# A change to a kernel

A Trainium2 kernel in raw Bass for eight cores. Each change is traced through the code before it is run; then its result is given, and at the end why.

## The inputs

From the reference program:

~~~python
kernel_name = 'mk_macaron_d2_jaxref_r8_9ea596'
~~~

The reference program's inputs, by name, type and shape, before any split over the cores:

~~~text
L0_attn_x: float32 [32, 256, 128]
L0_attn_w_qkv: float32 [384, 128]
L0_attn_w_proj: float32 [128, 128]
L0_attn_b_proj: float32 [128]
L0_ffn_W_r: float32 [128, 128]
L0_ffn_W_k: float32 [128, 128]
L0_ffn_W_v: float32 [128, 128]
L0_ffn_mu_r: float32 [128]
L0_ffn_mu_k: float32 [128]
L1_attn_W_qkv: float32 [128, 3072]
L1_attn_b_qkv: float32 [3072]
L1_attn_W_out: float32 [1024, 128]
L1_attn_b_out: float32 [128]
L1_ffn_weight: float32 [128, 128]
L1_ffn_alpha: float32 [1]
L1_ffn_bias: float32 [128]
~~~

## The kernel

This version passes the check below. Parts that the changes do not touch are left out, as marked.

~~~python
from contextlib import ExitStack
import numpy as np
import concourse.bass as bass
import concourse.mybir as mybir
from concourse.bass_utils import run_bass_kernel_spmd
F32 = mybir.dt.float32
F32R = mybir.dt.float32r
ALU = mybir.AluOpType
ACT = mybir.ActivationFunctionType
AX_X = mybir.AxisListType.X
CORES = 8
BATCH, S, C = 32, 256, 128
NB = BATCH // CORES
P = 128
J = S // P
H, D = 16, 64
HD = H * D
# ... lines 18 to 20 left out
PG = PAIRS // G
VW = 96
ATTN0_SCALE = float(1.0 / np.sqrt(8.0).astype(np.float32))
# ... lines 24 to 38 stand in the diff
    if value > 0:
        eng.wait_ge(sem, value)
class Pair:
# ... lines 42 to 50 left out
def macaron_kernel(nc, x_in, w_qkv0, w_proj0, b_proj0, W_r, W_k, W_v, mu_r, mu_k,
                   W_qkv1, b_qkv1, W_out1, b_out1, w_tern, alpha, bias_tern, pos_t, x_out):
    ctx = ExitStack()
    with ctx:
        def sb(name, shape, dt=F32):
            return ctx.enter_context(nc.sbuf_tensor(name, shape, dt))
        def sem(name):
            return ctx.enter_context(nc.semaphore(name))
        def sems(prefix, names):
            return {n: sem(f"{prefix}_{n}") for n in names.split()}
        x = sb("x", [P, NB, J, C])
        ident, ones = sb("ident", [P, P]), sb("ones", [P, P])
        stats = sb("stats", [P, NB, J, 6])
        moments = sb("moments", [P, NB, J, 2])
        var_eps, rstd = sb("var_eps", [P, NB, J]), sb("rstd", [P, NB, J])
        minus_half = sb("minus_half", [P, J])
        w_raw = sb("w_raw", [P, 8, P])
        FR, FK, FV, WQ, WK, WV, WP, TW = range(8)
        wT = sb("wT", [P, 8, P])
        wr_prev, wk_prev = sb("wr_prev", [P, P]), sb("wk_prev", [P, P])
        w_A = sb("w_A", [P, P])
        mu_rows = sb("mu_rows", [2, P])
        mu = sb("mu", [P, 4])
        bqkv_rows = sb("bqkv_rows", [3 * PAIRS, P])
# ... lines 75 to 81 stand in the diff
        work = sb("work", [P, NB, WORK])
# ... lines 83 to 90 stand in the diff
        wout = sb("wout", [P, PAIRS, C])
        bqkv = sb("bqkv", [P, 3, PAIRS])
        bqk = bqkv[:, 0:2]
# ... lines 94 to 104 left out
        outputs = sb("outputs", [P, 4 * HD])
# ... lines 106 to 108 left out
        banks = [ctx.enter_context(nc.psum_tensor(f"bank{i}", [P, 512], F32)) for i in range(8)]
        def halves(b, w=C):
            return banks[b][:, 0:J * w].rearrange("p (j c) -> p j c", j=J)
        def two(ap):
            return ap.rearrange("p (j c) -> p j c", j=J)
# ... lines 114 to 122 left out
        x_flat = x[:, :, :, :].rearrange("p b j c -> p b (j c)")
        N_CONSTS = 4
        MU_BANK, FR_BANK, FKV_BANK, ATTN0_BANK, TERN_BANK, BQKV_BANK = 2, 6, 3, 3, 3, 3
# ... lines 126 to 165 left out
        def setup_pe(pe):
# ... lines 167 to 171 left out
            for i, k in enumerate((FK, FV)):
                mm = pe.transpose(banks[FKV_BANK][:, i * P:(i + 1) * P], w_raw[:, k, :], ident[:, :])
# ... lines 174 to 176 left out
        def zeros_act(act):
            act.wait_ge(u["consts_ready"], N_CONSTS)
            act.activation(q_rest[:, 1].rearrange("p i (h c) -> p (i h) c", c=P),
                           ones[:, :].unsqueeze(1).to_broadcast([P, PAIRS * J, P]), ACT.Copy,
                           scale=0.0).then_inc(u["attn1_zeroed"], 1)
        def setup_dve(dve):
# ... lines 183 to 187 left out
            for out, share in ((wT[:, FR, :], mu[:, 0:1]), (wr_prev[:, :], mu[:, 2:3])):
                dve.tensor_scalar(out, banks[FR_BANK][:, 0:P], share, None, ALU.mult).then_inc(u["ffn_w_ready"], 1)
        def setup_act(act):
            act.wait_ge(u["mu_ready"], 3)
            act.wait_ge(u["ffn_wT_ready"], 2)
            for out, share in ((wT[:, FK, :], mu[:, 1:2]), (wk_prev[:, :], mu[:, 3:4])):
                act.activation(out, banks[FKV_BANK][:, 0:P], ACT.Copy, scale=share).then_inc(u["ffn_w_ready"], 1)
            act.activation(wT[:, FV, :], banks[FKV_BANK][:, P:2 * P], ACT.Copy, scale=0.25).then_inc(u["ffn_w_ready"], 1)
        N_FFN_W = 5
        def attn0_w_pe(pe):
            pe.wait_ge(u["attn0_w_loaded"], 16 * 2)
            pe.wait_ge(u["ffn_w_ready"], N_FFN_W)
            pe.matmul(banks[ATTN0_BANK][:, 0:P], w_raw[:, WQ, :], w_raw[:, WK, :], start=True, stop=True)
# ... lines 201 to 210 stand in the diff
        def attn0_w_act(act):
            at = banks[ATTN0_BANK]
            act.wait_ge(u["attn0_wT_ready"], 1)
            act.activation(w_A[:, :], at[:, 0:P], ACT.Copy, scale=ATTN0_SCALE).then_inc(u["attn0_w_ready"], 1)
            act.copy(wT[:, WV:WP + 1, :].rearrange("p k c -> p (k c)"), at[:, P:3 * P]).then_inc(u["attn0_w_ready"], 1)
        def tern_abs_dve(dve):
            dve.wait_ge(u["tern_w_loaded"], 16 * 2)
            dve.tensor_reduce(tern[:, 0:1], w_raw[:, TW, :], AX_X, ALU.add,
                              apply_absolute_value=True).then_inc(u["tern_abs"], 1)
        def tern_w_dve(dve):
            at = banks[TERN_BANK]
            count = [0]
            def chained(ins):
                count[0] += 1
# ... lines 225 to 238 stand in the diff
        PIECE = 512
        PIECES = 3 * HD // PIECE
# ... lines 241 to 246 left out
        def w1_hi_act(i):
            def run(act):
                cols, (hi, _) = w1_piece(i)
                act.wait_ge(u["attn1_w_loaded"], 16)
                act.copy(hi, w1_raw[:, cols]).then_inc(u["w1_hi"], 1)
            return run
        def w1_lo(i):
            def run(eng):
                cols, (hi, lo) = w1_piece(i)
                eng.wait_ge(u["w1_hi"], i + 1)
                eng.tensor_tensor(lo, w1_raw[:, cols], hi.bitcast(F32), ALU.subtract).then_inc(u["w1_lo"], 1)
            return run
        def v_ones_pool(pool):
            pool.memset(v1[:, :, :, D:VW], 1.0).then_inc(u["v_ones"], 1)
        def bqkv_pe(pe):
            pe.wait_ge(u["tern_w_ready"], 1)
            pe.wait_ge(u["attn1_b_loaded"], 16 * 4)
            pe.transpose(banks[BQKV_BANK][:, 0:3 * PAIRS], bqkv_rows[:, :],
                         ident[0:3 * PAIRS, 0:3 * PAIRS]).then_inc(u["bqkv_T_ready"], 1)
        def bqkv_act(act):
            act.wait_ge(u["bqkv_T_ready"], 1)
            act.copy(bqkv[:, :, :].rearrange("p z i -> p (z i)"),
                     banks[BQKV_BANK][:, 0:3 * PAIRS]).then_inc(u["bqk_ready"], 1)
        def bv_rows_pe(pe):
            pe.wait_ge(u["bqk_ready"], 1)
            for i in range(PAIRS):
                mm = pe.matmul(banks[BQKV_BANK][:, P:2 * P], bqkv[:, 2, i:i + 1].to_broadcast([P, P]), wout[:, i, :],
                               start=(i == 0), stop=(i == PAIRS - 1))
            mm.then_inc(u["bv_rows_ready"], 1)
        def bout_dve(dve):
            dve.wait_ge(u["bias_loaded"], 16 * 3)
            dve.wait_ge(u["bv_rows_ready"], 1)
# ... lines 279 to 287 stand in the diff
        def ln_moments(dve, q, s):
            for j in range(J):
                dve.wait_ge(q["stats"], J * s + j + 1)
                dve.bn_aggr(moments[:, s, j, :], stats[:, s, j, :]).then_inc(q["moments"], 1)
        def ln_deviation(pool, q, s):
            pool.wait_ge(q["moments"], J * (s + 1))
            pool.tensor_scalar(var_eps[:, s, :], moments[:, s, :, 1], EPS, None, ALU.add).then_inc(q["var_ready"], 1)
            pool.wait_ge(q["var_ready"], s + 1)
            pool.tensor_tensor(rstd[:, s, :], var_eps[:, s, :], minus_half[:, :], ALU.pow).then_inc(q["rstd"], 1)
        def ln_normalise(dve, q, s):
            dve.wait_ge(q["rstd"], s + 1)
            for j in range(J):
# ... lines 300 to 306 stand in the diff
            for j in range(J):
                pe.wait_ge(q["xn_ready"], J * s + j + 1)
                mm = pe.transpose(out[:, j, :], xn[:, s, j, :], ident[:, :])
            mm.then_inc(q["t_ready"], 1)
        CHAIN_BANKS = ([(0, 1)] * 5, [(4, 6)] * 5, [(7, 7)] * 5, [(5, 5)] * AWAY + [(7, 7)] * (5 - AWAY))
        def bank_a(s, at):
            return banks[CHAIN_BANKS[s][at][0]][:, 0:S]
        def bank_b(s, at):
            return banks[CHAIN_BANKS[s][at][1]][:, S:2 * S]
        def shared(s, at):
            return CHAIN_BANKS[s][at][0] == CHAIN_BANKS[s][at][1]
        def enter_banks(pe, s, at):
            if s == 3 and at == AWAY:
# ... lines 320 to 331 stand in the diff
                    turn_tokens(eng, q, s, two(bank_a(s, at)))
                elif step == "keys":
# ... lines 334 to 337 left out
                    eng.matmul(bank_a(s, at), wk_prev[:, :], xT[:, s, 0:S], start=False, stop=True).then_inc(q["k_ready"], 1)
                elif step == "gates":
                    if shared(s, at):
                        eng.wait_ge(q["relu_ready"], s + 1)
                    for j in range(J):
                        eng.matmul(two(bank_b(s, at))[:, j, :], xT[:, s, 1 + j::J], wT[:, FR, :], start=True, stop=False)
                        mm = eng.matmul(two(bank_b(s, at))[:, j, :], xT[:, s, j:S:J], wr_prev[:, :], start=False, stop=True)
                    mm.then_inc(q["r_ready"], 1)
                elif step == "values":
                    eng.wait_ge(q["kact_ready"], s + 1)
                    for j in range(J):
                        mm = eng.matmul(two(bank_a(s, at))[:, j, :], kact[:, s, j::J], wT[:, FV, :], start=True, stop=True)
# ... lines 350 to 365 left out
            def dve(eng, step, s):
# ... lines 367 to 380 left out
                elif step == "branch":
                    eng.wait_ge(q["gate_ready"], s + 1)
                    eng.wait_ge(q["kv_ready"], s + 1)
                    eng.scalar_tensor_tensor(out=branch[:, s, :], in0=gate[:, s, :], scalar=1.0, in1=bank_a(s, at),
                                             op0=ALU.add, op1=ALU.mult).then_inc(q["branch_ready"], 1)
                elif step == "update":
                    update(eng, s)
            def update(eng, s):
                eng.wait_ge(q["branch_ready"], s + 1)
                eng.tensor_tensor(x_flat[:, s, :], x_flat[:, s, :], branch[:, s, :],
                                  ALU.add).then_inc(q["updated"], 1)
            def pool(eng, step, s):
# ... lines 393 to 396 left out
                else:
                    update(eng, s)
# ... lines 399 to 408 stand in the diff
                    enter_banks(eng, s, at)
                    turn_tokens(eng, q, s, two(bank_a(s, at)))
                elif step == "queries":
# ... lines 412 to 414 left out
                    eng.matmul(bank_b(s, at), w_A[:, :], xT[:, s, 1:1 + S], start=True, stop=True).then_inc(q["xA_ready"], 1)
                elif step == "values":
                    for c in range(J):
                        mm = eng.matmul(two(bank_a(s, at))[:, c, :], xT[:, s, 1 + c * P:1 + (c + 1) * P], wT[:, WV, :],
                                        start=True, stop=True)
                    mm.then_inc(q["v_ready"], 1)
                elif step == "scores":
                    eng.wait_ge(q["xA_copied"], s + 1)
                    if shared(s, at):
                        eng.wait_ge(q["v_copied"], s + 1)
                    for j in range(J):
# ... lines 426 to 451 stand in the diff
                if step == "turned":
                    eng.wait_ge(q["t_ready"], s + 1)
                    eng.copy(in_order(xT[:, s, 1:1 + S]), two(bank_a(s, at))).then_inc(q["xT_ready"], 1)
                elif step == "queries":
                    eng.wait_ge(q["xA_ready"], s + 1)
                    if shared(s, at):
                        eng.wait_ge(q["v_ready"], s + 1)
                    eng.copy(xA[:, s, :], bank_b(s, at)).then_inc(q["xA_copied"], 1)
# ... lines 460 to 480 stand in the diff
                    ln_stats(eng, q, s)
                elif step == "moments":
                    ln_moments(eng, q, s)
                elif step == "normalise":
                    ln_normalise(eng, q, s)
                elif step == "maxima":
# ... lines 487 to 495 stand in the diff
                    eng.tensor_tensor(x_flat[:, s, :], x_flat[:, s, :], bank_b(s, at), ALU.add).then_inc(q["updated"], 1)
            def pool(eng, step, s):
                if step == "deviation":
                    ln_deviation(eng, q, s)
                elif step == "normalise":
                    ln_normalise(eng, q, s)
# ... lines 502 to 515 stand in the diff
                    eng.wait_ge(q["xT_ready"], s + 1)
                    for j in range(J):
                        mm = eng.matmul(two(bank_b(s, at))[:, j, :], xT[:, s, 1 + j * P:1 + (j + 1) * P], wT[:, TW, :],
                                        start=True, stop=True)
                    mm.then_inc(q["y_ready"], 1)
            def act(eng, step, s):
                eng.wait_ge(q["t_ready"], s + 1)
                eng.copy(xT[:, s, 1:1 + S], bank_a(s, at)).then_inc(q["xT_ready"], 1)
            def dve(eng, step, s):
                if step == "stats":
                    eng.wait_ge(before["updated"], s + 1)
# ... lines 527 to 550 stand in the diff
            def act(eng, step, s):
                eng.wait_ge(q["t_ready"], s + 1)
# ... lines 553 to 559 stand in the diff
                elif step == "normalise":
                    ln_normalise(eng, q, s)
# ... lines 562 to 565 left out
            def pool(eng, step, s):
                if step == "deviation":
                    ln_deviation(eng, q, s)
                elif step == "normalise":
                    ln_normalise(eng, q, s)
# ... lines 571 to 582 stand in the diff
        layer_sems = (f_a, a_b, f_c, t_d, s_e)
        layers = (ffn_layer(0, f_a, None), attn0_layer(1, a_b, f_a), ffn_layer(2, f_c, a_b), tern_layer(3, t_d, f_c),
# ... lines 585 to 591 left out
        Q_BANK, K_BANK, MAX_BANK, MISC, S_BANK, O_BANK = 0, 1, 2, 3, (4, 5), 6
        LAST_BANK = (Q_BANK, K_BANK)
# ... lines 594 to 621 left out
        def last_normed(t):
            if PAIRS - 1 in (last_output(t, 0) or ()):
                return NB - 1
            use = misc_use(t, 0)
            return use[2] if use and use[:2] == ("output", OUT_LAST) else None
        STAGE = {"keys": 0, "queries": 0, "sums": 0, "split keys": 0, "split queries": 0, "rest of keys": 0,
                 "rest of queries": 1, "place again": 1, "maxima 0": 3, "maxima 1": 3, "turn maxima": 3,
# ... lines 629 to 640 stand in the diff
            if name in ("misc 0", "misc 1"):
                use, last = misc_use(t, int(name[-1])), last_output(t, int(name[-1]))
# ... lines 643 to 650 left out
            if name == "deviation":
                return last_normed(t) is not None
            if name in ("bias", "store"):
# ... lines 654 to 659 stand in the diff
            use = misc_use(t, int(name[-1]))
            if engine == "pe":
                if use is None:
                    return PART_US["pe", "outputs"] * len(last_output(t, int(name[-1])))
                return MISC_US[use[0]] * (2 if use[:2] == ("output", OUT_LAST) else 1)
# ... lines 665 to 678 stand in the diff
        def misc_ready(engine, t, place):
            use, last = misc_use(t, place), last_output(t, place)
# ... lines 681 to 688 left out
            if engine == "dve" and what == "tern project":
                return max(misc_done("pe", use), done("pool", "bias", t.n - 1))
            if engine != "pe":
# ... lines 692 to 698 stand in the diff
                return max(free_at, misc_done("act", ("turn", TG - 1, b)))
            if what == "tern turn":
                return max(free_at, done("dve", "normalise", (b + 2) * PAIRS + NORMALISE_AT))
            return max(free_at, misc_done("act", ("tern turn", 0, b)))
        def part_ready(engine, name, t):
# ... lines 704 to 711 left out
                return done("dve", "misc 0", n)
            if name == "bias":
# ... lines 714 to 724 stand in the diff
            if name == "split keys":
                return max(done("dve", "sums", n), done("pe", "scores 1", n - PAIRS))
# ... lines 727 to 730 left out
            if name == "rest of queries":
                return done("act", "split queries", n)
# ... lines 733 to 739 stand in the diff
            if engine == "dve" and name[:6] == "maxima":
                return max(done("pe", name, n), done("pe", "turn maxima", n - 2))
# ... lines 742 to 753 stand in the diff
                           done("pe", "weigh odd" if name[-1] == "1" else "weigh even", n - 2))
            if name == "weigh even":
# ... lines 756 to 760 left out
        ATTN0_W, TERN_W, SPLITS, BIASES, ZEROS = range(NB, NB + 5)
# ... lines 762 to 768 left out
                 ("sp", "place again"), ("sp", "place maxima"), ("sp", "store")]
        LOOP = NB + 5
# ... lines 771 to 794 stand in the diff
        ready = [*STARTS, *LOADED] + [0.0] * len(PARTS)
        ended, part_end, misc_end, pe_us = {}, {}, {}, []
        def passed(s, layer, step):
            return (layer, step) not in {planned[::2][:2] for planned in chain_plan[s][place[s]:]}
        def could_begin(s):
            layer, engine, step = chain_plan[s][place[s]][:3]
            if s >= LOOP:
# ... lines 802 to 813 stand in the diff
                       act=("misc 0", "exp 0", "exp 1", "turned maxima", "split queries", "misc 1", "split keys"),
                       dve=("rest of queries", "maxima 0", "maxima 1", "norm", "misc 0", "normalise", "sums", "misc 1"),
                       pool=("rest of keys", "deviation", "bias"), sp=("place again", "place maxima", "store"))
        def order(s):
            layer, engine, step = chain_plan[s][place[s]][:3]
# ... lines 819 to 821 left out
        while any(place[s] < len(chain_plan[s]) for s in range(CHAINS)):
            begins = {s: could_begin(s) for s in range(CHAINS) if place[s] < len(chain_plan[s])}
            soonest = min(begins, key=begins.get)
            engine = chain_plan[soonest][place[soonest]][1]
            s = min((s for s in begins if chain_plan[s][place[s]][1] == engine
                     and begins[s] <= begins[soonest] + (LEAD[s] if s < LOOP else SLACK)), key=order)
            begin = begins[s]
# ... lines 829 to 833 left out
            if s >= LOOP:
                part_end[engine, step, layer] = begin + us
                if step[:4] == "misc":
                    use = misc_use(Pair(layer), int(step[-1])) or (
# ... lines 838 to 845 left out
        at, seen = 0.0, False
        for k, (begin, s, layer, step) in enumerate(chain_steps["pe"]):
# ... lines 848 to 903 left out
                    eng.wait_ge(layer_sems[AWAY - 1]["updated"], NB)
# ... lines 905 to 1101 left out
                    eng.tensor_tensor(x[:, b], x[:, b], halves(MISC), ALU.add).then_inc(q["updated"], 1)
# ... lines 1103 to 1108 left out
                    eng.tensor_tensor(x[:, b], x[:, b], halves(MISC), ALU.add).then_inc(t_f["updated"], 1)
# ... lines 1110 to 1146 left out
        def attn1_pool(eng):
            def part(name, t):
# ... lines 1149 to 1155 left out
                elif name == "deviation":
                    b = last_normed(t)
                    ln_deviation(eng, t_f, b)
# ... lines 1159 to 1164 stand in the diff
        def attn1_sync(eng):
            def part(name, t):
                if name == "place again":
# ... lines 1168 to 1211 left out
INPUTS = ['L0_attn_x', 'L0_attn_w_qkv', 'L0_attn_w_proj', 'L0_attn_b_proj', 'L0_ffn_W_r', 'L0_ffn_W_k', 'L0_ffn_W_v',
# ... lines 1213 to 1229 left out
    shared = {f"in_{name}": np.ascontiguousarray(inputs[name]) for name in INPUTS[1:]}
# ... lines 1231 to 1235 left out
~~~

## The check

Each version is built for the chip and then run in the instruction-level simulator with its race detector on. The run must end, and the outputs must be finite and agree with the reference within bounds. A version can fail by a data race, a semaphore race, a deadlock, NaN or inf, wrong values, a read of memory that it has not written, or a refusal by the build. The simulator fills memory that was never written with NaN and refuses most reads of bytes that still belong to an earlier tile. The race detector takes semaphore waits and drains, with what follows from them, as order. Queue order serves between TensorE's matmuls and transposes, except in the row-tile case below; on another engine it does not order a compute instruction's write after an earlier compute instruction's read, whatever the distance. It also counts as data races, when nothing orders them, two engines on one PSUM bank and 32-partition quadrant, reads included; two matmuls from different row tiles of one tiling mode into one bank and quadrant; and two Pool instructions in which different Q7 cores both read or both write the same 16 partitions, the cores being counted from each operand's start partition. A wait on an engine's compute instruction covers its earlier compute instructions. Most reads of SBUF or PSUM bytes last written under another tensor's name are refused, padding included.

## Change 1, to the kernel above

~~~diff
--- before.py
+++ after.py
@@ -24,15 +24,15 @@
 ATTN1_SCALE = float(1.0 / np.sqrt(D))
 EPS = 1e-5
 WARM_UP, KEEP_WARM = 16, 25
-STARTS = (0.77, 4.65, 6.38, 8.64)
-FIRST_WEIGHTS, LOADED = 4.3, (8.0, 9.0, 22.0, 18.5, 8.0)
-HOP, CHAIN, PLACED = 0.467, 0.404, 0.503
-LEAD, SLACK = (1.61, 0.25, 0.0, 0.18, 2.33, 0.92, 1.67, 0.02, 0.11), 0.257
-RANK = (-1, -1, 3, 1, 6, 8, -1, 24, -1)
+STARTS = (2.6, 7.0, 7.3, 7.6)
+FIRST_WEIGHTS, LOADED = 6.5, (8.0, 9.0, 22.0, 18.5, 8.0)
+HOPS_IN = (0.29, 0.13, 0.13, 0.13, 2.0)
+LEAD, SLACK = (0.5, 0.25) + (0.0,) * 7, 0.4
+RANK = (-1, -1, -1, -1) + (-1,) * 5
 NEVER = 1e6
-DVE_PIECES = (0, 1, 2, 3)
+DVE_PIECES = (0, 1, 4, 5)
 NORM, UPDATE = "dve", "dve"
-WARM_GAP, WARM_SHARE = 0.109, 0.409
+WARM_GAP, WARM_SHARE = 0.3, 0.6
 AWAY = 2
 SIDE = True
 def wait(eng, sem, value):
@@ -75,7 +75,7 @@
         bproj_b, bout_b, btern_b = sb("bproj_b", [P, C]), sb("bout_b", [P, C]), sb("btern_b", [P, C])
         alpha_b = sb("alpha_b", [P, 1])
         tern = sb("tern", [P, 4])
-        tern_neg = sb("tern_neg", [P, P])
+        tern_neg, tern_w = sb("tern_neg", [P, P]), sb("tern_w", [P, P])
         xn = sb("xn", [P, NB, J, C])
         xT = sb("xT", [P, NB, 1 + S])
         WORK = 8 * S
@@ -83,8 +83,8 @@
         def tile(at, count):
             return work[:, :, at * S:(at + count) * S]
         relu, gate, kact, branch = (tile(i, 1) for i in range(4))
-        xA, v0, orow = tile(0, 1), tile(2, 1), tile(3, 1)
-        prob, probT = tile(4, 2), tile(6, 2)
+        xA, v0, shares = tile(0, 1), tile(2, 1), tile(3, 1)
+        prob, mixed = tile(4, 2), tile(6, 2)
         nmax0, den0, rden0 = (sb(n, [P, NB, J]) for n in ("nmax0", "den0", "rden0"))
         wqk_hi, wqk_lo = sb("wqk_hi", [P, 2, HD], F32R), sb("wqk_lo", [P, 2, HD], F32R)
         wv_hi, wv_lo = sb("wv_hi", [P, HD], F32R), sb("wv_lo", [P, HD], F32R)
@@ -201,10 +201,8 @@
             for i, k in enumerate((WV, WP)):
                 mm = pe.transpose(banks[ATTN0_BANK][:, (i + 1) * P:(i + 2) * P], w_raw[:, k, :], ident[:, :])
             mm.then_inc(u["attn0_wT_ready"], 1)
-        def tern_w_pe(pe):
+        def tern_sum_pe(pe):
             pe.wait_ge(u["attn0_w_ready"], 2)
-            pe.wait_ge(u["tern_w_loaded"], 16 * 2)
-            pe.transpose(banks[TERN_BANK][:, 0:P], w_raw[:, TW, :], ident[:, :]).then_inc(u["tern_wT_ready"], 1)
             pe.wait_ge(u["tern_abs"], 1)
             pe.matmul(banks[TERN_BANK][:, P:P + 1], ones[:, :], tern[:, 0:1], start=True, stop=True
                       ).then_inc(u["tern_sum"], 1)
@@ -225,14 +223,20 @@
                 ins.then_inc(u["tern_chain"], 1)
                 dve.wait_ge(u["tern_chain"], count[0])
             dve.wait_ge(u["tern_sum"], 1)
-            dve.wait_ge(u["tern_wT_ready"], 1)
             chained(dve.tensor_scalar(tern[:, 1:2], at[:, P:P + 1], 1.0 / (C * C), 0.7, ALU.mult, ALU.mult))
             chained(dve.tensor_scalar(tern[:, 2:3], tern[:, 1:2], -1.0, None, ALU.mult))
-            chained(dve.tensor_scalar(tern_neg[:, :], at[:, 0:P], tern[:, 2:3], None, ALU.is_lt))
-            chained(dve.scalar_tensor_tensor(out=wT[:, TW, :], in0=at[:, 0:P], scalar=tern[:, 1:2],
+            chained(dve.tensor_scalar(tern_neg[:, :], w_raw[:, TW, :], tern[:, 2:3], None, ALU.is_lt))
+            chained(dve.scalar_tensor_tensor(out=tern_w[:, :], in0=w_raw[:, TW, :], scalar=tern[:, 1:2],
                                              in1=tern_neg[:, :], op0=ALU.is_gt, op1=ALU.subtract))
-            dve.tensor_scalar(wT[:, TW, :], wT[:, TW, :], alpha_b[:, 0:1], 0.5, ALU.mult,
-                              ALU.mult).then_inc(u["tern_w_ready"], 1)
+            chained(dve.tensor_reduce(tern[:, 3:4], tern_w[:, :], AX_X, ALU.add))
+            chained(dve.tensor_scalar(tern[:, 2:3], tern[:, 3:4], -1.0 / C, None, ALU.mult))
+            chained(dve.tensor_scalar(tern_w[:, :], tern_w[:, :], tern[:, 2:3], alpha_b[:, 0:1], ALU.add, ALU.mult))
+        def tern_turn_pe(pe):
+            pe.wait_ge(u["tern_chain"], 7)
+            pe.transpose(banks[TERN_BANK][:, 0:P], tern_w[:, :], ident[:, :]).then_inc(u["tern_wT_ready"], 1)
+        def tern_turned_act(act):
+            act.wait_ge(u["tern_wT_ready"], 1)
+            act.activation(wT[:, TW, :], banks[TERN_BANK][:, 0:P], ACT.Copy, scale=0.5).then_inc(u["tern_w_ready"], 1)
         def late_setup_pool(pool):
             pool.wait_ge(u["bias_loaded"], 16 * 3)
             pool.tensor_scalar(btern_b[:, :], btern_b[:, :], 0.5, None, ALU.mult).then_inc(u["btern_ready"], 1)
@@ -279,9 +283,9 @@
             dve.tensor_tensor(bout_b[:, :], bout_b[:, :], banks[BQKV_BANK][:, P:2 * P],
                               ALU.add).then_inc(u["bout_ready"], 1)
         LN = "stats moments var_ready rstd xn_ready t_ready"
-        LN_PLAN = (("dve", "stats", 0.4), ("dve", "moments", 0.15), ("pool", "deviation", 0.96),
-                   (NORM, "normalise", 1.15 if NORM == "pool" else 0.6), ("pe", "turn", 0.22))
-        BIAS_PLAN = (("pool", "bias", 0.7, SIDE),)
+        LN_PLAN = (("dve", "stats", 0.57), ("dve", "moments", 0.34), ("pool", "deviation", 1.05),
+                   (NORM, "normalise", 1.6 if NORM == "pool" else 0.72), ("pe", "turn", 0.22))
+        BIAS_PLAN = (("pool", "bias", 0.74, SIDE),)
         def ln_stats(dve, q, s):
             for j in range(J):
                 dve.bn_stats(stats[:, s, j, :], x[:, s, j, :]).then_inc(q["stats"], 1)
@@ -300,7 +304,6 @@
                 dve.tensor_scalar(xn[:, s, j, :], x[:, s, j, :], moments[:, s, j, 0:1], rstd[:, s, j:j + 1],
                                   ALU.subtract, ALU.mult).then_inc(q["xn_ready"], 1)
         def add_bias(pool, q, s, row):
-            pool.wait_ge(q["xn_ready"], J * (s + 1))
             pool.tensor_tensor(x[:, s], x[:, s], row[:, :].unsqueeze(1).to_broadcast([P, J, C]),
                                ALU.add).then_inc(q["bias_added"], 1)
         def turn_tokens(pe, q, s, out):
@@ -320,12 +323,12 @@
                 pe.wait_ge(s_e["x_lo_ready"], 3)
         def ffn_layer(at, q, before):
             first = before is None
-            APART = LN_PLAN + (("act", "turned", 0.27), ("pe", "keys", 0.85), ("pe", "gates", 0.85, SIDE),
-                               ("act", "relu", 0.27), ("act", "square", 0.31), ("act", "gate", 0.27, SIDE),
-                               ("pe", "values", 0.43), ("dve", "branch", 0.34), (UPDATE, "update", 0.34 if UPDATE == "dve" else 0.75))
-            SHARED = LN_PLAN + (("act", "turned", 0.27), ("pe", "keys", 0.85), ("act", "relu", 0.27),
-                                ("act", "square", 0.31), ("pe", "gates", 0.85), ("pe", "values", 0.43),
-                                ("act", "gate", 0.27), ("dve", "branch", 0.34), (UPDATE, "update", 0.34 if UPDATE == "dve" else 0.75))
+            APART = LN_PLAN + (("act", "turned", 0.38), ("pe", "keys", 0.86), ("pe", "gates", 0.9, SIDE),
+                               ("act", "relu", 0.38), ("act", "square", 0.38), ("act", "gate", 0.38, SIDE),
+                               ("pe", "values", 0.45), ("dve", "branch", 0.5), (UPDATE, "update", 0.42 if UPDATE == "dve" else 0.75))
+            SHARED = LN_PLAN + (("act", "turned", 0.38), ("pe", "keys", 0.86), ("act", "relu", 0.38),
+                                ("act", "square", 0.38), ("pe", "gates", 0.9), ("pe", "values", 0.45),
+                                ("act", "gate", 0.38), ("dve", "branch", 0.5), (UPDATE, "update", 0.42 if UPDATE == "dve" else 0.75))
             def pe(eng, step, s):
                 if step == "turn":
                     enter_banks(eng, s, at)
@@ -399,10 +402,10 @@
             return dict(plan=[SHARED if shared(s, at) else APART for s in range(NB)], pe=pe, act=act, dve=dve, pool=pool)
         def attn0_layer(at, q, before):
             PLAN = LN_PLAN + BIAS_PLAN + (
-                ("act", "turned", 0.27), ("pe", "queries", 0.43), ("pe", "values", 0.43, SIDE), ("act", "queries", 0.27),
-                ("act", "values", 0.27, SIDE), ("pe", "scores", 0.85), ("dve", "maxima", 0.6), ("act", "exp", 0.9),
-                ("pe", "turn probs", 0.43), ("act", "turned probs", 0.48), ("dve", "denominators", 0.1, SIDE),
-                ("pe", "weigh", 0.85), ("act", "divide", 0.32), ("pe", "project", 0.43), ("dve", "update", 0.34))
+                ("act", "turned", 0.38), ("pe", "queries", 0.43), ("pe", "values", 0.45, SIDE), ("act", "queries", 0.38),
+                ("act", "values", 0.38, SIDE), ("pe", "scores", 0.85), ("dve", "maxima", 0.69), ("act", "exp 0", 0.68),
+                ("dve", "share 0", 0.52, SIDE), ("act", "exp 1", 0.68), ("dve", "share 1", 0.52), ("pe", "mix", 0.9),
+                ("act", "mixed", 0.59), ("pe", "weigh", 0.86), ("dve", "update", 0.42))
             def pe(eng, step, s):
                 A, B = CHAIN_BANKS[s][at]
                 if step == "turn":
@@ -426,26 +429,22 @@
                         mm = eng.matmul(halves(B, S)[:, j, :], xA[:, s, j * P:(j + 1) * P], xT[:, s, 1:1 + S],
                                         start=True, stop=True)
                     mm.then_inc(q["s_ready"], 1)
-                elif step == "turn probs":
+                elif step == "mix":
                     eng.wait_ge(q["v_copied"], s + 1)
+                    if shared(s, at):
+                        eng.wait_ge(q["exp_ready"], J * (s + 1))
                     for j in range(J):
-                        eng.wait_ge(q["exp_ready"], J * (s + 1) if shared(s, at) else J * s + j + 1)
+                        eng.wait_ge(q["share_ready"], J * s + j + 1)
                         for c in range(J):
-                            mm = eng.transpose(halves(A, S)[:, c, j * P:(j + 1) * P],
-                                               prob[:, s, j * S + c * P:j * S + (c + 1) * P], ident[:, :])
-                    mm.then_inc(q["pT_ready"], 1)
+                            mm = eng.matmul(halves(A, S)[:, c, j * P:(j + 1) * P],
+                                            prob[:, s, j * S + c * P:j * S + (c + 1) * P],
+                                            shares[:, s, j * C:(j + 1) * C], start=True, stop=True)
+                    mm.then_inc(q["mix_ready"], 1)
                 elif step == "weigh":
-                    eng.wait_ge(q["pT_copied"], s + 1)
-                    for j in range(J):
-                        for c in range(J):
-                            mm = eng.matmul(two(bank_b(s, at))[:, j, :], probT[:, s, c * S + j * P:c * S + (j + 1) * P],
-                                            v0[:, s, c * P:(c + 1) * P], start=(c == 0), stop=(c == J - 1))
-                    mm.then_inc(q["o_ready"], 1)
-                elif step == "project":
-                    eng.wait_ge(q["o_copied"], J * (s + 1))
-                    for j in range(J):
-                        mm = eng.matmul(two(bank_b(s, at))[:, j, :], orow[:, s, j * C:(j + 1) * C], wT[:, WP, :],
-                                        start=True, stop=True)
+                    eng.wait_ge(q["mixed"], s + 1)
+                    for c in range(J):
+                        mm = eng.matmul(bank_b(s, at), v0[:, s, c * P:(c + 1) * P], mixed[:, s, c * S:(c + 1) * S],
+                                        start=(c == 0), stop=(c == J - 1))
                     mm.then_inc(q["y_ready"], 1)
             def act(eng, step, s):
                 A, B = CHAIN_BANKS[s][at]
@@ -460,21 +459,14 @@
                 elif step == "values":
                     eng.wait_ge(q["v_ready"], s + 1)
                     eng.copy(v0[:, s, :], bank_a(s, at)).then_inc(q["v_copied"], 1)
-                elif step == "exp":
+                elif step in ("exp 0", "exp 1"):
+                    j = int(step[-1])
                     eng.wait_ge(q["max_ready"], s + 1)
-                    for j in range(J):
-                        eng.activation(prob[:, s, j * S:(j + 1) * S], halves(B, S)[:, j, :], ACT.Exp,
-                                       bias=nmax0[:, s, j:j + 1],
-                                       accum_out=den0[:, s, j:j + 1]).then_inc(q["exp_ready"], 1)
-                elif step == "turned probs":
-                    eng.wait_ge(q["pT_ready"], s + 1)
-                    eng.copy(probT[:, s, :], banks[A][:, :]).then_inc(q["pT_copied"], 1)
-                elif step == "divide":
-                    eng.wait_ge(q["den_ready"], s + 1)
-                    eng.wait_ge(q["o_ready"], s + 1)
-                    for j in range(J):
-                        eng.activation(two(orow[:, s, :])[:, j], two(bank_b(s, at))[:, j], ACT.Copy,
-                                       scale=rden0[:, s, j:j + 1]).then_inc(q["o_copied"], 1)
+                    eng.activation(prob[:, s, j * S:(j + 1) * S], halves(B, S)[:, j, :], ACT.Exp,
+                                   bias=nmax0[:, s, j:j + 1], accum_out=den0[:, s, j:j + 1]).then_inc(q["exp_ready"], 1)
+                elif step == "mixed":
+                    eng.wait_ge(q["mix_ready"], s + 1)
+                    eng.copy(mixed[:, s, :], banks[A][:, :]).then_inc(q["mixed"], 1)
             def dve(eng, step, s):
                 if step == "stats":
                     eng.wait_ge(before["updated"], s + 1)
@@ -487,9 +479,13 @@
                     eng.wait_ge(q["s_ready"], s + 1)
                     eng.tensor_reduce(nmax0[:, s, :], halves(CHAIN_BANKS[s][at][1], S), AX_X, ALU.max,
                                       negate=True).then_inc(q["max_ready"], 1)
-                elif step == "denominators":
-                    eng.wait_ge(q["exp_ready"], J * (s + 1))
-                    eng.reciprocal(rden0[:, s, :], den0[:, s, :]).then_inc(q["den_ready"], 1)
+                elif step in ("share 0", "share 1"):
+                    j = int(step[-1])
+                    eng.wait_ge(q["exp_ready"], J * s + j + 1)
+                    eng.reciprocal(rden0[:, s, j:j + 1], den0[:, s, j:j + 1]).then_inc(q["den_ready"], 1)
+                    eng.wait_ge(q["den_ready"], J * s + j + 1)
+                    eng.tensor_scalar(shares[:, s, j * C:(j + 1) * C], wT[:, WP, :], rden0[:, s, j:j + 1], None,
+                                      ALU.mult).then_inc(q["share_ready"], 1)
                 elif step == "update":
                     eng.wait_ge(q["y_ready"], s + 1)
                     eng.wait_ge(q["bias_added"], s + 1)
@@ -502,14 +498,29 @@
                 elif step == "bias":
                     if s == 0:
                         eng.wait_ge(u["bias_loaded"], 16 * 3)
+                    eng.wait_ge(q["xn_ready"], J * (s + 1))
                     add_bias(eng, q, s, bproj_b)
             return dict(plan=[PLAN] * NB, pe=pe, act=act, dve=dve, pool=pool)
+        def turn_x(pe, s, out):
+            for j in range(J):
+                mm = pe.transpose(out[:, j, :], x[:, s, j, :], ident[:, :])
+            return mm
+        def tern_update(dve, q, s, y):
+            dve.wait_ge(q["y_ready"], s + 1)
+            dve.wait_ge(q["rstd"], s + 1)
+            dve.wait_ge(q["bias_added"], s + 1)
+            for j in range(J):
+                dve.scalar_tensor_tensor(out=x[:, s, j, :], in0=y[:, j, :], scalar=rstd[:, s, j:j + 1],
+                                         in1=x[:, s, j, :], op0=ALU.mult, op1=ALU.add).then_inc(q["updated"], 1)
         def tern_layer(at, q, before):
-            PLAN = LN_PLAN + BIAS_PLAN + (("act", "turned", 0.27), ("pe", "project", 0.43), ("dve", "update", 0.34))
+            PLAN = (("pe", "turn", 0.22, SIDE), ("dve", "stats", 0.57), ("act", "turned", 0.38, SIDE),
+                    ("pool", "bias", 0.74, SIDE), ("dve", "moments", 0.34), ("pe", "project", 0.45, SIDE),
+                    ("pool", "deviation", 1.05), ("dve", "update", 0.7))
             def pe(eng, step, s):
                 if step == "turn":
                     enter_banks(eng, s, at)
-                    turn_tokens(eng, q, s, two(bank_a(s, at)))
+                    eng.wait_ge(before["updated"], s + 1)
+                    turn_x(eng, s, two(bank_a(s, at))).then_inc(q["t_ready"], 1)
                 elif step == "project":
                     if s == 0:
                         eng.wait_ge(u["tern_w_ready"], 1)
@@ -527,24 +538,20 @@
                     ln_stats(eng, q, s)
                 elif step == "moments":
                     ln_moments(eng, q, s)
-                elif step == "normalise":
-                    ln_normalise(eng, q, s)
                 elif step == "update":
-                    eng.wait_ge(q["y_ready"], s + 1)
-                    eng.wait_ge(q["bias_added"], s + 1)
-                    eng.tensor_tensor(x_flat[:, s, :], x_flat[:, s, :], bank_b(s, at), ALU.add).then_inc(q["updated"], 1)
+                    tern_update(eng, q, s, two(bank_b(s, at)))
             def pool(eng, step, s):
                 if step == "deviation":
                     ln_deviation(eng, q, s)
-                elif step == "normalise":
-                    ln_normalise(eng, q, s)
                 elif step == "bias":
                     if s == 0:
                         eng.wait_ge(u["btern_ready"], 1)
+                    eng.wait_ge(q["t_ready"], s + 1)
+                    eng.wait_ge(q["stats"], J * (s + 1))
                     add_bias(eng, q, s, btern_b)
             return dict(plan=[PLAN] * NB, pe=pe, act=act, dve=dve, pool=pool)
         def split_layer(at, q, before):
-            PLAN = LN_PLAN + BIAS_PLAN + (("act", "high", 0.27), ("dve", "low", 0.34))
+            PLAN = LN_PLAN + BIAS_PLAN + (("act", "high", 0.38), ("dve", "low", 0.48))
             def pe(eng, step, s):
                 enter_banks(eng, s, at)
                 turn_tokens(eng, q, s, two(bank_a(s, at)))
@@ -553,7 +560,7 @@
                 eng.copy(x_hi[:, s, :], bank_a(s, at)).then_inc(q["x_hi_ready"], 1)
             def dve(eng, step, s):
                 if step == "stats":
-                    eng.wait_ge(before["updated"], s + 1)
+                    eng.wait_ge(before["updated"], J * (s + 1))
                     ln_stats(eng, q, s)
                 elif step == "moments":
                     ln_moments(eng, q, s)
@@ -571,12 +578,13 @@
                 elif step == "bias":
                     if s == 0:
                         eng.wait_ge(u["bout_ready"], 1)
+                    eng.wait_ge(q["xn_ready"], J * (s + 1))
                     add_bias(eng, q, s, bout_b)
             return dict(plan=[PLAN] * NB, pe=pe, act=act, dve=dve, pool=pool)
         FFN = LN + " xT_ready k_ready r_ready relu_ready gate_ready kact_ready kv_ready branch_ready updated"
         f_a, f_c = sems("fa", FFN), sems("fc", FFN)
         a_b = sems("ab", LN + " bias_added xT_ready xA_ready v_ready xA_copied v_copied s_ready "
-                              "max_ready exp_ready pT_ready pT_copied den_ready o_ready o_copied y_ready updated")
+                              "max_ready exp_ready den_ready share_ready mix_ready mixed y_ready updated")
         t_d = sems("td", LN + " bias_added xT_ready y_ready updated")
         s_e = sems("se", LN + " bias_added x_hi_ready x_lo_ready")
         t_f = sems("tf", LN + " bias_added xT_ready y_ready updated")
@@ -629,12 +637,12 @@
                  "turned maxima": 3, "place maxima": 3, "scores 0": 5, "scores 1": 5, "exp 0": 5, "exp 1": 5,
                  "weigh even": 5, "weigh odd": 6, "norm": 6}
         MISC_PARTS = ("misc 0", "misc 1", "normalise", "deviation", "bias", "store")
-        PART_US = {("pe", "maxima"): 0.24, ("pe", "weigh"): 0.9, ("pe", "scores"): 0.48, ("pe", "keys"): 0.36,
-                   ("pe", "queries"): 0.36, ("pe", "turn"): 0.11, ("pe", "outputs"): 0.45,
-                   ("act", "exp"): 0.6, ("act", "turned"): 0.22, ("act", "split"): 0.8, ("act", "misc"): 0.6,
-                   ("dve", "rest"): 0.8, ("dve", "maxima"): 0.69, ("dve", "norm"): 0.6, ("dve", "sums"): 0.42,
-                   ("dve", "normalise"): 0.6, ("dve", "output"): 1.0, ("dve", "tern"): 0.42,
-                   ("pool", "rest"): 1.5, ("pool", "deviation"): 1.0, ("pool", "bias"): 0.75, ("sp", "place"): 1.35,
+        PART_US = {("pe", "maxima"): 0.236, ("pe", "weigh"): 0.9, ("pe", "scores"): 0.475, ("pe", "keys"): 0.354,
+                   ("pe", "queries"): 0.354, ("pe", "turn"): 0.11, ("pe", "outputs"): 0.45,
+                   ("act", "exp"): 0.59, ("act", "turned"): 0.27, ("act", "split"): 0.86, ("act", "misc"): 0.59,
+                   ("dve", "rest"): 0.96, ("dve", "maxima"): 0.69, ("dve", "norm"): 0.7, ("dve", "sums"): 0.48,
+                   ("dve", "normalise"): 0.72, ("dve", "output"): 1.35, ("dve", "tern"): 0.42,
+                   ("pool", "rest"): 1.6, ("pool", "deviation"): 1.05, ("pool", "bias"): 0.75, ("sp", "place"): 0.9,
                    ("sp", "store"): 0.5}
         MISC_US = {"values": 0.71, "turn": 0.44, "output": 0.9, "tern turn": 0.25, "tern project": 0.45}
         def has_part(engine, name, t):
@@ -654,6 +662,7 @@
                 use = misc_use(t, 1)
                 return bool(use) and use[0] == ("tern turn" if name == "bias" else "tern project")
             return t.exists
+        HOPS = dict(zip(("pe", "act", "dve", "pool", "sp"), HOPS_IN))
         def part_us(engine, name, t):
             if name[:4] != "misc":
                 return PART_US[engine, name.split()[0]]
@@ -665,14 +674,14 @@
             if engine == "act":
                 return PART_US["act", "misc"]
             return PART_US["dve", "tern" if use and use[0] == "tern project" else "output"]
-        def done(engine, name, n, us=HOP):
-            return part_end.get((engine, name, n), NEVER) + us if n >= 0 else 0.0
-        def misc_done(engine, use, us=HOP):
-            return misc_end.get((engine, *use), NEVER) + us
+        def done(engine, name, n):
+            return part_end.get((engine, name, n), NEVER) + HOPS[engine] if n >= 0 else 0.0
+        def misc_done(engine, use):
+            return misc_end.get((engine, *use), NEVER) + HOPS[engine]
         def misc_freed(t, place):
             before = misc_before(t, place)
             if before is None:
-                return max(ended.get((0, END), NEVER), ended.get((BIASES, 0), NEVER)) + HOP
+                return max(ended.get((0, END), NEVER), ended.get((BIASES, 0), NEVER)) + HOPS["dve"]
             if before[0] == "output" and before[1] != OUT_LAST:
                 return 0.0
             return misc_done("act" if before[0] in ("values", "turn", "tern turn") else "dve", before)
@@ -692,7 +701,7 @@
                 return misc_done("pe", use)
             free_at = misc_freed(t, place)
             if what == "values":
-                return max(free_at, ended.get((b, END), NEVER) + HOP)
+                return max(free_at, ended.get((b, END), NEVER) + HOPS["dve"])
             if what == "turn":
                 return max(free_at, done("dve", "norm", b * PAIRS + 2 * part + 1))
             if what == "output":
@@ -714,11 +723,11 @@
                 return done("dve", "normalise", b * PAIRS + NORMALISE_AT)
             if name == "store":
                 return done("dve", "misc 1", n)
-            loaded = ended.get((b, END), NEVER) + HOP
+            loaded = ended.get((b, END), NEVER) + HOPS["dve"]
             if name == "keys":
-                return max(loaded, done("dve", "sums", n - 1), ended.get((SPLITS, PIECES - 1), NEVER) + HOP)
+                return max(loaded, done("dve", "sums", n - 1), ended.get((SPLITS, PIECES - 1), NEVER) + HOPS["dve"])
             if name == "queries":
-                return max(loaded, done("dve", "rest of queries", n - 1), ended.get((SPLITS, PIECES - 1), NEVER) + HOP)
+                return max(loaded, done("dve", "rest of queries", n - 1), ended.get((SPLITS, PIECES - 1), NEVER) + HOPS["dve"])
             if name == "sums":
                 return max(done("pe", "keys", n), done("pool", "rest of keys", n - 2), done("act", "split keys", n - 2),
                            ended.get((BIASES, 0), NEVER))
@@ -733,7 +742,7 @@
             if name == "place again":
                 return max(done("act", "split queries", n), done("act", "split keys", n))
             if name == "maxima 0" and engine == "pe":
-                return max(done("pool", "rest of keys", n), done("sp", "place again", n, PLACED),
+                return max(done("pool", "rest of keys", n), done("sp", "place again", n),
                            done("act", "turned maxima", n - 1))
             if name == "maxima 1" and engine == "pe":
                 return done("dve", "maxima 0", n)
@@ -742,12 +751,12 @@
             if name == "turn maxima":
                 return done("dve", "maxima 1", n)
             if name == "turned maxima":
-                return max(done("pe", "turn maxima", n), done("sp", "place maxima", n - 2, PLACED))
+                return max(done("pe", "turn maxima", n), done("sp", "place maxima", n - 2))
             if name == "place maxima":
                 return done("act", "turned maxima", n)
             if name[:6] == "scores":
-                first = [] if n else [ended.get((1, END), NEVER) + HOP, ended.get((3, AWAY - 1), NEVER) + HOP]
-                return max([done("sp", "place maxima", n, PLACED), done("dve", "rest of queries", n),
+                first = [] if n else [ended.get((1, END), NEVER) + HOPS["dve"], ended.get((3, AWAY - 1), NEVER) + HOPS["dve"]]
+                return max([done("sp", "place maxima", n), done("dve", "rest of queries", n),
                             done("act", "exp" + name[6:], n - 1)] + first)
             if name[:3] == "exp":
                 return max(done("pe", "scores" + name[3:], n),
@@ -771,24 +780,25 @@
         CHAINS = LOOP + len(PARTS)
         chain_plan = [[(at, *planned) for at, layer in enumerate(layers) for planned in layer["plan"][s]] for s in range(NB)]
         chain_plan.append([(0, *planned) for planned in (
-            ("pe", attn0_w_pe, 0.45), ("act", attn0_w_act, 0.5))])
+            ("pe", attn0_w_pe, 0.45), ("act", attn0_w_act, 0.66))])
         chain_plan.append([(0, *planned) for planned in (
-            ("dve", tern_abs_dve, 0.2), ("pe", tern_w_pe, 0.25), ("dve", tern_w_dve, 1.7),
+            ("dve", tern_abs_dve, 0.3), ("pe", tern_sum_pe, 0.11), ("dve", tern_w_dve, 2.0),
+            ("pe", tern_turn_pe, 0.11), ("act", tern_turned_act, 0.3),
             ("pool", late_setup_pool, 0.6))])
         chain_plan.append([(i, *planned) for i in range(PIECES) for planned in (
-            ("act", w1_hi_act(i), 0.52),
-            ("dve", w1_lo(i), 0.6, SIDE) if i in DVE_PIECES else ("pool", w1_lo(i), 1.23, SIDE))])
+            ("act", w1_hi_act(i), 0.59),
+            ("dve", w1_lo(i), 0.75, SIDE) if i in DVE_PIECES else ("pool", w1_lo(i), 1.3, SIDE))])
         chain_plan.append([(0, *planned) for planned in (
-            ("pe", bqkv_pe, 0.1), ("act", bqkv_act, 0.1), ("pe", bv_rows_pe, 1.8), ("dve", bout_dve, 0.2),
+            ("pe", bqkv_pe, 0.1), ("act", bqkv_act, 0.2), ("pe", bv_rows_pe, 1.8), ("dve", bout_dve, 0.3),
             ("pool", v_ones_pool, 0.9))])
         chain_plan.append([(par, "pool", zeros_pool(par), 1.8) for par in range(2)])
         for engine, *names in PARTS:
             chain_plan.append([(n, engine, name, part_us(engine, name, Pair(n))) for n in range(LAST_STEP + 1)
                                for name in names if has_part(engine, name, Pair(n))])
         END = len(layers) - 1
-        after = {(0, 1, "queries"): [(ATTN0_W, 0, HOP)], (0, END, "bias"): [(BIASES, 0, HOP)],
-                 (0, 3, "project"): [(TERN_W, 0, HOP)], (0, 3, "bias"): [(TERN_W, 0, HOP)],
-                 (TERN_W, 0, tern_w_pe): [(ATTN0_W, 0, HOP)], (BIASES, 0, bqkv_pe): [(TERN_W, 0, HOP)], (3, AWAY, "turn"): [(2, END, HOP)]}
+        after = {(0, 1, "queries"): [(ATTN0_W, 0)], (0, END, "bias"): [(BIASES, 0)], (0, 3, "project"): [(TERN_W, 0)],
+                 (0, 3, "bias"): [(TERN_W, 0)], (TERN_W, 0, tern_sum_pe): [(ATTN0_W, 0)],
+                 (BIASES, 0, bqkv_pe): [(TERN_W, 0)], (3, AWAY, "turn"): [(2, END)]}
         chain_steps = {name: [] for name in ("pe", "act", "dve", "pool", "sp")}
         free = dict.fromkeys(chain_steps, 0.0)
         place, last = [0] * CHAINS, [None] * CHAINS
@@ -802,12 +812,12 @@
                 return max(free[engine], part_ready(engine, step, Pair(layer)))
             if 0 < s < NB and place[s - 1] < len(chain_plan[s - 1]) and not passed(s - 1, layer, step):
                 return NEVER
-            hop = 0.0 if last[s] is None else CHAIN if last[s] == engine else HOP
+            hop = 0.0 if last[s] is None else HOPS[last[s]]
             begin = max(free[engine], ready[s] + hop)
             if (s, layer, step) == (0, 0, "keys"):
                 begin = max(begin, FIRST_WEIGHTS)
-            for chain, at, us in after.get((s, layer, step), ()):
-                begin = max(begin, ended.get((chain, at), NEVER) + us)
+            for chain, at in after.get((s, layer, step), ()):
+                begin = max(begin, ended.get((chain, at), NEVER) + HOPS["dve"])
             return begin
         IN_STEP = dict(pe=("maxima 0", "weigh odd", "misc 0", "maxima 1", "scores 0", "scores 1", "keys", "queries",
                            "turn maxima", "misc 1", "weigh even"),
@@ -1159,6 +1169,7 @@
                     eng.wait_ge(t_f["rstd"], b + 1)
                 elif name == "bias":
                     b = misc_use(t, 1)[2]
+                    eng.wait_ge(t_f["xn_ready"], J * (b + 1))
                     add_bias(eng, t_f, b, btern_b)
                     eng.wait_ge(t_f["bias_added"], b + 1)
             return part
~~~

### Trace

1. The diff, hunk by hunk.
   - Constants: scheduler estimates change. `HOP`, `CHAIN` and `PLACED` become `HOPS_IN`, and `DVE_PIECES` becomes (0, 1, 4, 5).
   - SBUF: adds `tern_w` [P, P]; renames `orow` to `shares` and `probT` to `mixed` at the same offsets.
   - Ternary set-up: PE sums only; DVE works on the unturned weight; then come a PE turn and an ACT copy.
   - Plan times change. `add_bias` loses its `xn_ready` wait, and callers gain waits.
   - attn0: "turn probs", "divide" and "project" go. "exp 0/1", "share 0/1", "mix", "mixed" and "weigh" replace them, with semaphores `share_ready`, `mix_ready` and `mixed`.
   - tern layer: turns raw x and scales by `rstd` in the update; `updated` rises by J per sequence. The split layer waits for `J * (s + 1)`.
   - Scheduler: `done`, `misc_done` and `after` use `HOPS`. The last pool bias gains its own wait.

2. Ternary chain count. `chained` runs for: scaled mean, negation, is_lt, is_gt/subtract, reduce, −1/C, add/mult. That is 7, and `tern_turn_pe` waits `tern_chain` 7. `tern[:, 2:3]` is rewritten at op 6 after its reader, op 3, and each op is followed by a DVE wait, so the WAR is ordered. Column 3 exists in `tern` [P, 4].

3. Who covers the loads? DVE waits `tern_w_loaded` 32 in `tern_abs_dve`, earlier on its queue; `w_raw[:, TW]` and `alpha_b` were read behind the same wait before. PE no longer reads the raw weight.

4. Bank 3. `tern_sum_pe` waits `attn0_w_ready` 2, so ACT has left it. DVE reads column P in op 1, and PE writes 0:P after chain 7. ACT then copies and increments `tern_w_ready`, on which `bqkv_pe` waits. No two engines meet there.

5. Ternary values. `w_raw` rows are output channels, so the free-axis sum over 128 inputs is each output's weight sum. Subtracting its mean gives x @ (W − mean) = (x − mean(x)) @ W. The update multiplies by `rstd`, which completes the norm. The last tern layer feeds an already centred xn, for which the centred weight gives the same product. Factors alpha and 0.5 both remain.

6. attn0 algebra. Old: O_j[q, ch] = prob @ v, then `matmul(..., orow, wT[:, WP, :])` = Σ_q O_j[q, ch]·rden[q]·WP[q, d]. New mix: out[k, d] = Σ_q prob_j[q, k]·rden[q]·WP[q, d], at bank A column c*256 + j*128. `mixed` copies all 512 columns. Weigh: Σ_k v0[k, ch]·mixed[k, (j, d)], with c=0 starting and c=1 adding. Result [ch, j*128+d] equals the old layout. The transposed-looking product is the one the old code made too.

7. attn0 banks. Sequence 0 uses A=0, B=1: mix j=0 writes bank 0 while ACT may still read bank 1. Bank 0's former reader is the v0 copy, closed by `v_copied`. Sequence 2 uses 7/7: mix waits `exp_ready` 2*(2+1)=6, so the scores are dead. Weigh waits `mixed` 3, so ACT has left bank 7. In the unshared case exp 1 precedes the `mixed` copy through `share_ready` and `mix_ready`. Weigh's accumulation sits in one region with no start between its two matmuls.

8. `shares` shares bytes with `branch`. The earlier branch reader is the update; attn0 "stats" waits on that `updated`, so DVE is ordered. The next branch write waits `kv_ready`, a PE increment after mix. The read of `wT[:, WP]` by DVE: ACT writes it before exp, since "queries" is placed after ATTN0_W ended; waiting on `exp_ready` covers that earlier ACT instruction.

9. Can counts of two sequences mix? "exp 0" and "exp 1" are separate steps. `passed(s - 1, layer, step)` checks only the same step. If ACT got exp0(1), exp0(2), exp1(1), then share 1 of sequence 1, waiting `exp_ready` 2*1+1+1=4, would be met by exp0(2), and `den0[:, 1, 1]` would be read unordered. The guard does not forbid this.

10. Does the planned order reach it? exp 1 needs share 0 placed first. With m1 the end of maxima(1): exp 0 ends m1+0.81, and share 0 and exp 1 are ready at m1+0.94. exp0(2) needs scores(2), 0.85 behind on PE at least, plus 0.13 and the same maxima, so m1+0.98 at the earliest if DVE starts maxima(1) as soon as scores(1) allow. The ffn layer spends 0.86+0.9 on PE per sequence for keys and gates, and attn0 queries and values add more, so a spacing near 1.7 is likelier. A DVE step of at most about 0.75 in front of share 0 usually still fits. Interleaving needs closer sequences or a busier DVE. `order` is left out, so the order cannot be derived fully; this stays open as a risk.

11. tern layer, s=0: turn waits f_c `updated` 1; DVE's branch read of the bank precedes it, and branch had waited on the gate. Bias (Pool) writes x after `t_ready` 1 and `stats` 2, so both x readers are done. Update waits `y_ready`, `rstd` and `bias_added`. `moments` is rewritten by the split layer only after DVE has waited on `rstd`, so Pool's read is over. For s=3, `updated` reaches 8 and the split layer waits 8. The operands are one PSUM and one SBUF input at partition 0, legal.

12. The removed `xn_ready` wait returns in attn0, split and final bias; tern replaces it as above. Every wait in the new plans concerns a step placed earlier, so the in-order queues cannot lock. `enter_banks` for sequence 3 still waits `x_lo_ready` 3.

13. Scheduler names: the printed uses of `HOP` are all replaced, `after` now holds pairs, and the loop unpacks pairs. `DVE_PIECES` only moves pieces; each waits `w1_hi` i+1. `tern_w` adds 512 bytes per partition; the total cannot be formed.

14. Forecast: the algebra, counts and bank hand-overs close. The riskiest access is DVE's read of `den0` behind `exp_ready` `J * s + j + 1`, sound while ACT issues exp 0 and exp 1 of a sequence together, which the timings favour but no line enforces. If it fails, a data race there is met first. A pass is the likelier outcome.

Verdict before the run: it passes the check (chance of passing: 62 in 100).

### Result

The version passed the check.

## Why change 1 passed

A near version failed with a data race:

~~~text
RaceCondition: Single-core race (core 0)
READ(x) without proper synchronization with prior op WRITE(x) which is Pool instruction #55, but this READ is only synchronized with Pool instructions through #54.
Prior Instruction I-470 :  PL TensorTensor out=[dt.float32@x_set+256:[[1024, 128], [1, 256]]] in=[dt.float32@x_set+256:[[1024, 128], [1, 256]], dt.float32@bout_b_set:[[128, 128], [0, 2], [1, 128]]] op=AluOpType.add  update:S[se_bias_added]++1
[cut]
~~~

From that version to this one:

~~~diff
--- before.py
+++ after.py
@@ -579,4 +579,5 @@
                     if s == 0:
                         eng.wait_ge(u["bout_ready"], 1)
+                    eng.wait_ge(q["xn_ready"], J * (s + 1))
                     add_bias(eng, q, s, bout_b)
             return dict(plan=[PLAN] * NB, pe=pe, act=act, dve=dve, pool=pool)
~~~

The removed line in `add_bias` kept Pool from changing `x` while the layer norm's normalise still read it. In the split layer Pool runs "deviation" and then "bias", with normalise on DVE between them in the plan. DVE's `ln_normalise` waits only on `q["rstd"]`, an earlier Pool instruction, and then reads `x[:, s, j, :]`. The bias write that follows on Pool must therefore wait for those reads. The version does so with `eng.wait_ge(q["xn_ready"], J * (s + 1))`, now in the caller: for s = 1 that is a count of 4, both normalise reads of sequences 0 and 1.

The near version lacks only this line before `add_bias(eng, q, s, bout_b)`. Its message names a Pool add of `bout_b` into `x_set+256`, which is sequence 1, as instruction #55. The read is ordered only through #54, likely the `rstd` write; the reader is cut and is likely the DVE normalise. Before the change the wait stood inside `add_bias`.

The deciding rule comes from the check's text and the message: on different engines only a semaphore wait or a drain, with what follows from it, orders accesses. The ternary layer needs no `xn_ready`: it turns raw `x`, and its bias waits `t_ready` and `stats` cover both readers.

On a chip. No chip run of this version is shown, and a pass in the simulator leaves that open.

The trace in hindsight. Step 12 decided it, since it finds `xn_ready` again in the attn0, split and final bias; step 11 closes the ternary layer. Step 12 does not name the reader that the wait protects, and step 14 calls the `den0` read riskiest instead. Recounted: `tern_chain` 7, `exp_ready` 6 in mix for sequence 2, `updated` 8 for the last sequence, and 4 in share 1 of sequence 1. Steps 9 and 10 leave the interleaving of "exp 0" and "exp 1" open, resting on the left-out body of `order` and estimated times. The pass settles that doubt for this build's order only; with other constants it is not run.

To carry over. When a wait moves out of a shared helper into its callers, list every caller and the other engines' reads of those bytes that come before the write in that caller, and check that each caller's waits cover those reads before the in-place write.
